# A change to a kernel

A Trainium2 kernel in Tile for eight cores. Each change is traced through the code before it is run; then its result is given, and at the end why.

## The inputs

From the reference program:

~~~python
kernel_name = 'mk_seq_preln_d1_jaxref_r8_117a78'
~~~

The reference program's inputs, by name, type and shape, before any split over the cores:

~~~text
L0_attn_x: bfloat16 [4, 512, 128]
L0_attn_ln_gamma: bfloat16 [128]
L0_attn_ln_beta: bfloat16 [128]
L0_attn_in_proj_w: bfloat16 [512, 128]
L0_attn_conv_w: bfloat16 [256, 4]
L0_attn_conv_b: bfloat16 [256]
L0_attn_x_proj_w: bfloat16 [40, 256]
L0_attn_dt_proj_w: bfloat16 [256, 8]
L0_attn_dt_proj_b: bfloat16 [256]
L0_attn_A_log: bfloat16 [256, 16]
L0_attn_D: bfloat16 [256]
L0_attn_out_proj_w: bfloat16 [128, 256]
L0_ffn_centroids: bfloat16 [8, 128]
L0_ffn_ln_g: bfloat16 [8, 128]
L0_ffn_ln_b: bfloat16 [8, 128]
L0_ffn_w1: bfloat16 [8, 512, 128]
L0_ffn_b1: bfloat16 [8, 512]
L0_ffn_w2: bfloat16 [8, 128, 512]
L0_ffn_b2: bfloat16 [8, 128]
~~~

## The kernel

This version passes the check below. Lines that stand in the diff are not repeated here, as marked.

~~~python
import concourse.bass as bass
import concourse.tile as tile
from concourse import mybir
AF = mybir.ActivationFunctionType
ALU = mybir.AluOpType
BF = mybir.dt.bfloat16
FH = mybir.dt.float16
F32 = mybir.dt.float32
PSUM = bass.MemoryType.PSUM
ALLC = ("core_a", "core_b", "hbm")
CHUNKS = [256, 256]
L = 512
NE = 4
def input_shard_spec():
    return {
        "L0_attn_x": (("core_b", "hbm"), None, None),
        "L0_attn_dt_proj_w": ("core_a", None),
        "L0_attn_dt_proj_b": ("core_a",),
        "L0_attn_A_log": ("core_a", None),
        "L0_attn_D": ("core_a",),
        "L0_ffn_w1": (ALLC, None, None),
        "L0_ffn_b1": (ALLC, None),
        "L0_ffn_w2": (ALLC, None, None),
        "L0_ffn_ln_g": (ALLC, None),
        "L0_ffn_ln_b": (ALLC, None),
    }
def col(ap):
    return ap.unsqueeze(1)
def kernel(tc, ins, outs):
    nc = tc.nc
    out = outs[0]
    I = {k.replace("L0_attn_", "").replace("L0_ffn_", ""): v for k, v in ins.items()}
    V, S, G, P, Y = nc.vector, nc.scalar, nc.gpsimd, nc.tensor, nc.sync
    offs = [sum(CHUNKS[:i]) for i in range(len(CHUNKS))]
    NCH = len(CHUNKS)
    with tc.tile_pool(name="w", bufs=1) as w, \
# ... lines 37 to 48 stand in the diff
        V.memset(idb[:], 1.0)
        wrm = sb([128, 512], BF, "wrm")
        V.memset(wrm[:], 0.0)
        xt = sb([128, 4, 128], BF, "xt")
        xsrc = I["x"][0].rearrange("(t p) d -> p t d", p=128)
        win = sb([128, 4, 128], BF, "win")
        cw = sb([128, 2, 4], BF, "cw")
        cb = sb([128, 2], BF, "cb")
        gb = sb([128, 2], BF, "gb")
        Al = sb([128, 16], BF, "Al")
        tD = sb([128, 2], BF, "tD")
        dtw = sb([128, 8], BF, "dtw")
        xpH = sb([128, 2, 256], BF, "xpH")
        xpD = sb([8, 256], BF, "xpD")
        w1n = sb([128, 4, 128], BF, "w1n")
        w2n = sb([128, 512], BF, "w2n")
        s3 = sb([128, 6], BF, "s3")
        opn = sb([128, 256], BF, "opn")
        cn = sb([8, 128], BF, "cn")
# ... lines 68 to 79 stand in the diff
        Y.dma_start(xpH[:, 1, :], I["x_proj_w"][24:40, :].unsqueeze(0).to_broadcast([8, 16, 256]))
        Y.dma_start(dtw[:], I["dt_proj_w"][:, :])
        Y.dma_start(xpD[:], I["x_proj_w"][0:8, :])
        Y.dma_start(cb[:], I["conv_b"].rearrange("(h p) -> p h", p=128))
        Y.dma_start(tD[:, 0:1], col(I["dt_proj_b"][:]))
        Y.dma_start(tD[:, 1:2], col(I["D"][:]))
        Y.dma_start(w1n[:], I["w1"][0].rearrange("(t p) d -> p t d", p=128))
        Y.dma_start(w2n[:], I["w2"][0])
        Y.dma_start(s3[:, 0:1], col(I["ln_g"][0]))
        Y.dma_start(s3[:, 1:2], col(I["ln_b"][0]))
        Y.dma_start(s3[:, 2:6], I["b1"][0].rearrange("(t p) -> p t", p=128))
        Y.dma_start(opn[:], I["out_proj_w"][:, :])
        Y.dma_start(cn[:], I["centroids"][:, :])
        Y.dma_start(b2r[:], I["b2"][:, :])
        hv = V.partition_id() // 4
        hp = P.partition_id() // 4
        eps = sb([128, 2], F32, "eps")
        V.memset(eps[:, 0:1], 1e-5)
        V.memset(eps[:, 1:2], 1e-10)
        idh = sb([128, 128], FH, "idh")
        V.tensor_copy(idh[:], idb[:])
        Z = sb([128, 248], FH, "Z")
        V.memset(Z[:], 0.0)
        V.memset(Z[:, 120:128], 1.0)
        G.affine_select(Z[:, 120:128], Z[:, 120:128], pattern=[[-16, 8]], compare_op=ALU.is_ge, fill=0.0, base=0,
                        channel_multiplier=1)
        G.affine_select(Z[:, 120:128], Z[:, 120:128], pattern=[[16, 8]], compare_op=ALU.is_ge, fill=0.0, base=15,
                        channel_multiplier=-1)
        hT = sb([128, L + 3], FH, "hT")
        V.memset(hT[:, 0:3], 0.0)
        yr = [sb([128, 8, c // 8], FH, f"yr{i}") for i, c in enumerate(CHUNKS)]
        fall = [sb([c // 2, 8, 128], BF, f"fall{i}") for i, c in enumerate(CHUNKS)]
        rr = [sb([128, 8, c // 8], FH, f"rr{i}") for i, c in enumerate(CHUNKS)]
        Wall = sb([128, 8, 1028], BF, "Wall")
        with tc.collective(replica_groups=[list(range(8))],
                           shared_outs=[Wall[:]] + [t[:] for t in rr] + [t[:] for t in yr] + [t[:] for t in fall],
                           sems=1 + 3 * NCH) as cc:
            def send(i, dst, src, **kw):
# ... lines 118 to 124 stand in the diff
            dg = sb([128, 2, 4, 128], BF, "dg")
            Wk = sb([128, 2, 4, 128], FH, "Wk")
            for hh in range(2):
                G.tensor_tensor(dg[:, hh], idb[:].unsqueeze(1).to_broadcast([128, 4, 128]),
                                cw[:, hh].unsqueeze(2).to_broadcast([128, 4, 128]), ALU.mult)
            st = sb([128, 4, 6], F32, "st")
            mv = sb([128, 4, 2], F32, "mv")
            for t in range(4):
                V.bn_stats(st[:, t, :], xt[:, t, :])
            for t in range(4):
                V.bn_aggr(mv[:, t, :], st[:, t, :])
# ... lines 136 to 178 stand in the diff
            V.tensor_copy(xpT[:], px4[:])
            cbf = sb([128, 2], F32, "cbf")
# ... lines 181 to 217 stand in the diff
            rid = sb([128, 144], FH, "rid")
            oT = sb([128, 2, 144], FH, "oT")
            V.bn_stats(cst[:, 0:6], cn[:])
            V.bn_aggr(cst[:, 6:8], cst[:, 0:6])
            V.tensor_scalar(cf[:], cn[:], cst[:, 6:7], None, ALU.subtract)
# ... lines 223 to 261 stand in the diff
            def prep_r():
                S.activation(rT[:], pr[:], AF.Copy)
                for c in range(NCH):
                    c0, n = offs[c], CHUNKS[c]
                    send(1 + 2 * NCH + c, rr[c][:], rT[:, c0:c0 + n].rearrange("p (s f) -> p s f", s=8),
                         rearrange="R p S f -> S p R f")
            s3f = sb([128, 6], F32, "s3f")
# ... lines 269 to 302 stand in the diff
                                 rhs=rid[:, 128 + 8 * k:136 + 8 * k], start=(k == 0), stop=(k == 1))
                V.tensor_scalar(oT[:, :, 128:136], pm2[:], 64.0, None, ALU.mult)
# ... lines 305 to 311 stand in the diff
            hs, yz, yps, pas = {}, {}, {}, {}
            seq = []
# ... lines 314 to 344 stand in the diff
                c, g0, per = seq[i]
                n, c0 = CHUNKS[c], offs[c]
                if g0 == 0:
                    hs[c] = kp.tile([128, 16, n], FH, name=f"hs{c}", tag="hs")
# ... lines 349 to 357 stand in the diff
            def ysum():
                i, hC = ylast.pop(0)
# ... lines 360 to 368 stand in the diff
                             stop=(g == 15))
            def gate(c):
                n, c0 = CHUNKS[c], offs[c]
                yz[c] = kp.tile([128, n], FH, name="yz", tag="yz")
                V.tensor_tensor(yz[c][:], yps[c][:], zs[:, c0:c0 + n], ALU.mult)
            def exchange(c):
                send(1 + c, yr[c][:], yz[c][:].rearrange("p (s f) -> p s f", s=8), rearrange="R p S f -> S p R f")
            def post(c):
                n, c0 = CHUNKS[c], offs[c]
                T, F = n // 2, n // 8
                d = {}
                N = min(512, 8 * T)
                last = c == NCH - 1
                def t_(shape, dt, name):
# ... lines 383 to 389 stand in the diff
                    P.matmul(px1[:, 128:136], lhsT=lr, rhs=rid[:, 136:144], start=False, stop=False)
                    for hh in range(2):
                        P.matmul(px1[:], lhsT=lts[hh], rhs=oT[:, hh, 0:136], start=False, stop=False)
                        P.matmul(px1[:, 128:136], lhsT=lts[hh], rhs=oT[:, hh, 136:144], start=False, stop=(hh == 1))
                def s_stats():
                    px1 = d["px1"]
                    s = t_([T, 48], F32, "ss")
                    V.bn_stats(s[:, 0:6], px1[:, 0:128])
                    V.bn_aggr(s[:, 6:8], s[:, 0:6])
                    S.activation(s[:, 16:17], s[:, 7:8], AF.Ln, bias=eps[0:T, 1:2], scale=1.0 + 1e-5)
                    S.activation(s[:, 17:18], s[:, 7:8], AF.Ln, bias=eps[0:T, 0:1])
                    S.activation(s[:, 18:20], s[:, 16:18], AF.Exp, scale=-0.5)
                    V.max(s[:, 8:16], px1[:, 128:136])
                    oh = t_([T, 8], BF, "oh")
                    V.tensor_scalar(oh[:], px1[:, 128:136], s[:, 8:9], None, ALU.is_equal)
                    D = t_([T, 8, T], BF, "D")
                    def mkD(eng, e0, e1):
                        eng.tensor_tensor(D[:, e0:e1], idb[0:T, 0:T].unsqueeze(1).to_broadcast([T, e1 - e0, T]),
                                          oh[:, e0:e1].unsqueeze(2).to_broadcast([T, e1 - e0, T]), ALU.mult)
                    if last:
                        mkD(G, 5, 8)
                        mkD(V, 0, 5)
                        warm(7)
                    else:
                        mkD(G, 0, 8)
                def s_mask():
                    px1, s, oh, D = d["px1"], d["ss"], d["oh"], d["D"]
# ... lines 417 to 448 stand in the diff
                    V.tensor_scalar(gt[:], oh[:], s[:, 23:24], None, ALU.mult)
                    V.tensor_scalar(s[:, 24:25], s[:, 19:20], 1.0, None, ALU.add)
                    V.scalar_tensor_tensor(s[:, 25:26], s[:, 6:7], -1.0, s[:, 19:20], ALU.mult, ALU.mult)
# ... lines 452 to 473 stand in the diff
                def s_out():
                    fin = t_([T, 128], BF, "fin")
                    V.tensor_tensor(fin[:], d["pf"][:], d["base"][:], ALU.add)
                    send(1 + NCH + c, fall[c][:], fin[:], repeat="R p f -> S p R f")
                    for b in range(4):
                        (Y if b < 2 or not last else S).dma_start(out[b, c0:c0 + n, :].rearrange("(r f) d -> f r d", r=8),
                                                      fall[c][b * F:(b + 1) * F])
                return [s_proj, s_stats, s_mask, s_l1, s_l2, s_sel, s_out]
            NS = len(seq)
# ... lines 483 to 504 stand in the diff
                    while ylast:
                        ysum()
                    gate(c)
                    exchange(c)
                    if c == 0:
                        pass
                    pending += post(c)
                    skip = 1
                    continue
                for f in todo.get(i, []):
                    f()
                if c == 1 and i == firstof[1]:
                    prep_b()
                if pending and i > firstof[c]:
                    pending.pop(0)()
            warm(7)
            while pending:
                pending.pop(0)()
~~~

## The check

Each version is built for the chip and then run in the instruction-level simulator with its race detector on. The run must end, and the outputs must be finite and agree with the reference within bounds. A version can fail by a data race, a semaphore race, a deadlock, NaN or inf, wrong values, a read of memory that it has not written, or a refusal by the build. The simulator fills memory that was never written with NaN and refuses most reads of bytes that still belong to an earlier tile. Tile gives a tile its slot at its first write; tiles of one tag take their slots in the order in which the code first writes them, while other ready work may be reordered; a deadlock over slots is found when the kernel is built. The race detector takes semaphore waits and drains, with what follows from them, as order. Queue order serves between TensorE's matmuls and transposes, except in the row-tile case below; on another engine it does not order a compute instruction's write after an earlier compute instruction's read, whatever the distance. It also counts as data races, when nothing orders them, two engines on one PSUM bank and 32-partition quadrant, reads included; two matmuls from different row tiles of one tiling mode into one bank and quadrant; and two Pool instructions in which different Q7 cores both read or both write the same 16 partitions, the cores being counted from each operand's start partition. A wait on an engine's compute instruction covers its earlier compute instructions. Most reads of SBUF or PSUM bytes last written under another tensor's name are refused, padding included.

## Change 1, to the kernel above

~~~diff
--- before.py
+++ after.py
@@ -37,12 +37,8 @@
             tc.tile_pool(name="k", bufs=2) as kp, \
             tc.tile_pool(name="ps", bufs=1, space=PSUM) as pp, \
             tc.manual_schedule():
-        def psA(shape, dt=F32):
-            return pp.tile(shape, dt, name="pa", tag="a", bufs=3)
-        def psM(shape, dt=F32):
-            return pp.tile(shape, dt, name="pm", tag="m", bufs=3)
-        def psB(shape, dt=F32):
-            return pp.tile(shape, dt, name="pb", tag="b", bufs=1)
+        def ps(shape, dt=F32):
+            return pp.tile(shape, dt, name="pm", tag="m", bufs=8)
         def sb(shape, dt, name):
             return w.tile(shape, dt, name=name)
         idb = sb([128, 128], BF, "idb")
@@ -68,12 +64,13 @@
         b2r = sb([8, 128], BF, "b2r")
         Y.dma_start(xt[:, 0:2], xsrc[:, 0:2])
         S.dma_start(xt[:, 2:4], xsrc[:, 2:4])
+        S.preload_act_table_set("natural_log_exp_and_others")
         Y.dma_start(cw[:], I["conv_w"].rearrange("(h p) k -> p h k", p=128))
-        S.dma_start(win[:], I["in_proj_w"].rearrange("(t p) d -> p t d", p=128))
-        S.dma_start(gb[:, 0:1], col(I["ln_gamma"][:]))
-        S.dma_start(gb[:, 1:2], col(I["ln_beta"][:]))
-        S.preload_act_table_set("natural_log_exp_and_others")
-        Y.dma_start(Al[:], I["A_log"][:, :])
+        Y.dma_start(win[:], I["in_proj_w"].rearrange("(t p) d -> p t d", p=128))
+        Y.dma_start(gb[:, 0:1], col(I["ln_gamma"][:]))
+        Y.dma_start(gb[:, 1:2], col(I["ln_beta"][:]))
+        with nc.allow_non_contiguous_dma(reason="small transposed table"):
+            Y.dma_start(Al[:], I["A_log"].rearrange("(g j) s -> (j s) g", j=8))
         G.affine_select(idb[:], idb[:], pattern=[[-1, 128]], compare_op=ALU.is_equal, fill=0.0, base=0,
                         channel_multiplier=1)
         Y.dma_start(xpH[:, 0, :], I["x_proj_w"][8:24, :].unsqueeze(0).to_broadcast([8, 16, 256]))
@@ -118,7 +115,7 @@
                 n = cc.remote_dma_broadcast_einops(dst, src, remote_sem=cc.sems[i], **kw)
                 cc.wait_inc(cc.sems[i], n, acquire=[dst])
             def warm(n):
-                pw = psB([128, 512])
+                pw = ps([128, 512])
                 for _ in range(n):
                     P.matmul(pw[:], lhsT=wrm[:, 0:128], rhs=wrm[:], start=True, stop=True)
             warm(8)
@@ -136,43 +133,40 @@
             lv = sb([128, 2, 4], F32, "lv")
             rs = sb([128, 2, 4], F32, "rs")
             Ae = sb([128, 16], F32, "Ae")
-            S.activation(Ae[:], Al[:], AF.Exp)
             S.activation(lv[:, 0, :], mv[:, :, 1], AF.Ln, bias=eps[:, 1:2], scale=1.0 + 1e-5)
             S.activation(rs[:, 0, :], lv[:, 0, :], AF.Exp, scale=-0.5)
             S.activation(lv[:, 1, :], mv[:, :, 1], AF.Ln, bias=eps[:, 0:1])
             S.activation(rs[:, 1, :], lv[:, 1, :], AF.Exp, scale=-0.5)
+            S.activation(Ae[:], Al[:], AF.Exp)
             S.preload_act_table_set("silu_and_others")
             gbf = sb([128, 2], F32, "gbf")
             V.tensor_copy(gbf[:], gb[:])
-            Ab = sb([128, 16], BF, "Ab")
-            V.tensor_scalar(Ab[:], Ae[:], -1.0, None, ALU.mult)
-            wzn = sb([128, 128], BF, "wzn")
-            V.tensor_copy(wzn[:], win[:, bass.ds(hv + 2, 1), :].rearrange("p a b -> p (a b)"))
             hk = sb([128, 4, 128], FH, "hk")
             for t in range(4):
                 V.tensor_scalar(hk[:, t, :], xt[:, t, :], mv[:, t, 0:1], rs[:, 0, t:t + 1], ALU.subtract, ALU.mult)
+            wzn = sb([128, 128], BF, "wzn")
+            V.tensor_copy(wzn[:], win[:, bass.ds(hv + 2, 1), :].rearrange("p a b -> p (a b)"))
             pk = []
             for hh in range(2):
-                pk.append(psM([128, 512]))
+                pk.append(ps([128, 512]))
                 P.matmul(pk[hh][:], lhsT=win[:, hh, :], rhs=dg[:, hh].rearrange("p a b -> p (a b)"), start=True, stop=True)
-            pz = psM([128, 128], BF)
-            P.transpose(pz[:], wzn[:], idb[:])
-            pT = psA([128, 512], FH)
+            pd = ps([8, 128], BF)
+            P.transpose(pd[:], dtw[:], idb[:])
+            pT = ps([128, 512], FH)
             for t in range(4):
                 P.transpose(pT[:, t * 128:(t + 1) * 128], hk[:, t, :], idh[:])
-            wz = sb([128, 128], BF, "wz")
-            S.activation(Wk[:, 0].rearrange("p a b -> p (a b)"), pk[0][:], AF.Copy)
-            S.activation(wz[:], pz[:], AF.Copy)
-            V.tensor_scalar(hT[:, 3:3 + 256], pT[:, 0:256], gbf[:, 0:1], gbf[:, 1:2], ALU.mult, ALU.add)
-            S.activation(hT[:, 3 + 256:], pT[:, 256:512], AF.Identity, scale=gbf[:, 0:1], bias=gbf[:, 1:2])
-            V.tensor_copy(Wk[:, 1].rearrange("p a b -> p (a b)"), pk[1][:])
-            pd = psM([8, 128], BF)
-            P.transpose(pd[:], dtw[:], idb[:])
-            dtwT = sb([8, 128], BF, "dtwT")
-            px4 = psM([128, 4, 128], BF)
+            pz = ps([128, 128], BF)
+            P.transpose(pz[:], wzn[:], idb[:])
+            px4 = ps([128, 4, 128], BF)
             for k in range(2):
                 for hh in range(2):
                     P.transpose(px4[:, k * 2 + hh, :], xpH[:, k, hh * 128:hh * 128 + 128], idb[:])
+            wz = sb([128, 128], BF, "wz")
+            S.activation(Wk[:, 0].rearrange("p a b -> p (a b)"), pk[0][:], AF.Copy)
+            V.tensor_scalar(hT[:, 3:], pT[:], gbf[:, 0:1], gbf[:, 1:2], ALU.mult, ALU.add)
+            V.tensor_copy(wz[:], pz[:])
+            V.tensor_copy(Wk[:, 1].rearrange("p a b -> p (a b)"), pk[1][:])
+            dtwT = sb([8, 128], BF, "dtwT")
             xpT = sb([128, 4, 128], BF, "xpT")
             Wdt = sb([128, 2, 128], FH, "Wdt")
             V.tensor_copy(dtwT[:], pd[:])
@@ -181,37 +175,33 @@
             V.tensor_copy(cbf[:], cb[:])
             xc = sb([128, 2, L], FH, "xc")
             zs = sb([128, L], FH, "zs")
-            pzz = psA([128, L])
-            P.matmul(pzz[:], lhsT=wz[:], rhs=hT[:, 3:], start=True, stop=True)
-            S.activation(zs[:], pzz[:], AF.Silu)
             for hh in range(2):
-                px = psA([128, L])
+                px = ps([128, L])
                 for k in range(4):
                     P.matmul(px[:], lhsT=Wk[:, hh, k, :], rhs=hT[:, k:k + L], start=(k == 0), stop=(k == 3))
                 S.activation(xc[:, hh, :], px[:], AF.Silu, bias=cbf[:, hh:hh + 1])
                 if hh == 0:
-                    pw = psM([128, 2, 128])
+                    pzz = ps([128, L])
+                    P.matmul(pzz[:], lhsT=wz[:], rhs=hT[:, 3:], start=True, stop=True)
+                    S.activation(zs[:], pzz[:], AF.Silu)
+                    pw = ps([128, 2, 128])
                     for k in range(2):
                         P.matmul(pw[:, k, :], lhsT=xpD[:, k * 128:k * 128 + 128], rhs=dtwT[:], start=True, stop=True)
                     V.tensor_copy(Wdt[:], pw[:])
             S.preload_act_table_set("softplus")
-            selA = sb([128, 16, 8, 16], BF, "selA")
             selE = sb([128, NE, 8, 16], FH, "selE")
-            if NE:
-                G.tensor_copy(selE[:].rearrange("p g j s -> p (g j) s"),
-                              idb[:, 0:8 * NE].unsqueeze(2).to_broadcast([128, 8 * NE, 16]))
-            for q in range(4):
-                G.tensor_tensor(selA[:, 4 * q:4 * q + 4].rearrange("p g j s -> p (g j) s"),
-                                idb[:, 32 * q:32 * q + 32].unsqueeze(2).to_broadcast([128, 32, 16]),
-                                Ab[:].unsqueeze(1).to_broadcast([128, 32, 16]), ALU.mult)
+            G.tensor_copy(selE[:].rearrange("p g j s -> p (g j) s"),
+                          idb[:, 0:8 * NE].unsqueeze(2).to_broadcast([128, 8 * NE, 16]))
+            Asc = sb([128, 16], F32, "Asc")
+            G.tensor_scalar(Asc[:], Ae[:], -1.0, None, ALU.mult)
             tDf = sb([128, 2], F32, "tDf")
             V.tensor_copy(tDf[:], tD[:])
             dD = sb([128, 128], FH, "dD")
             V.tensor_scalar(dD[:], idh[:], tDf[:, 1:2], 1.0 / 64, ALU.mult, ALU.mult)
             rk = sb([128, 4, 128], FH, "rk")
             for t in range(4):
-                V.tensor_scalar(rk[:, t, :], xt[:, t, :], mv[:, t, 0:1], rs[:, 1, t:t + 1], ALU.subtract, ALU.mult)
-            V.tensor_tensor(rk[:], rk[:], xt[:], ALU.add)
+                G.tensor_scalar(rk[:, t, :], xt[:, t, :], mv[:, t, 0:1], rs[:, 1, t:t + 1], ALU.subtract, ALU.mult)
+            G.tensor_tensor(rk[:], rk[:], xt[:], ALU.add)
             cf = sb([8, 128], F32, "cf")
             cst = sb([8, 8], F32, "cst")
             ch = sb([8, 2, 128], FH, "ch")
@@ -223,39 +213,39 @@
             V.tensor_copy(ch[:, 0, :], cf[:])
             V.tensor_tensor(ch[:, 1, :], cf[:], ch[:, 0, :], ALU.subtract)
             V.tensor_copy(rid[:, 0:128], idh[:])
-            pdt = psM([128, L])
-            pBC = psB([128, 2, L])
-            pB, pC = pBC[:, 0, :], pBC[:, 1, :]
+            pB = ps([128, L])
+            pC = ps([128, L])
+            pdt = ps([128, L])
             for hh in range(2):
                 P.matmul(pdt[:], lhsT=Wdt[:, hh, :], rhs=xc[:, hh, :], start=(hh == 0), stop=(hh == 1))
             for k, pbc in ((0, pB), (1, pC)):
                 for hh in range(2):
-                    P.matmul(pbc, lhsT=xpT[:, 2 * k + hh, :], rhs=xc[:, hh, :], start=(hh == 0), stop=(hh == 1))
+                    P.matmul(pbc[:], lhsT=xpT[:, 2 * k + hh, :], rhs=xc[:, hh, :], start=(hh == 0), stop=(hh == 1))
             Bs = sb([128, L], FH, "Bs")
             Cs = sb([128, L], FH, "Cs")
-            sp = sb([128, L], F32, "sp")
-            dth = sb([128, 2, L], BF, "dth")
-            du = sb([128, L], FH, "du")
+            pk_ = [sb([128, 3 * n // 2], F32, f"pk{c}") for c, n in enumerate(CHUNKS)]
+            dts = [pk_[c][:, 0:n] for c, n in enumerate(CHUNKS)]
+            dus = [pk_[c][:, n:3 * n // 2].bitcast(FH) for c, n in enumerate(CHUNKS)]
+            dth = sb([128, 2, CHUNKS[0]], BF, "dth")
+            dub = [sb([128, 16, 3 * n // 2], F32, f"dub{c}") for c, n in enumerate(CHUNKS)]
+            n0 = CHUNKS[0]
             for c in range(NCH):
+                S.activation(dts[c], pdt[:, offs[c]:offs[c] + CHUNKS[c]], AF.Softplus, bias=tDf[:, 0:1])
+            S.preload_act_table_set("natural_log_exp_and_others")
+            def make_du(c):
                 sl = slice(offs[c], offs[c] + CHUNKS[c])
-                S.activation(sp[:, sl], pdt[:, sl], AF.Softplus, bias=tDf[:, 0:1])
-            S.preload_act_table_set("natural_log_exp_and_others")
-            def after_dt(c):
-                sl = slice(offs[c], offs[c] + CHUNKS[c])
-                V.scalar_tensor_tensor(du[:, sl], sp[:, sl], 0.125,
+                V.scalar_tensor_tensor(dus[c], dts[c], 0.125,
                                        xc[:, bass.ds(hv, 1), sl].rearrange("p a b -> p (a b)"), ALU.mult, ALU.mult)
-                V.tensor_copy(dth[:, 0, sl], sp[:, sl])
-                V.tensor_tensor(dth[:, 1, sl], sp[:, sl], dth[:, 0, sl], ALU.subtract)
-                V.tensor_scalar(Bs[:, sl], pBC[:, 0, sl], 0.125, None, ALU.mult)
-            after_dt(0)
-            dub = sb([128, 16, L], FH, "dub")
             def spread(c):
-                c0, n = offs[c], CHUNKS[c]
+                n = CHUNKS[c]
                 for g in range(NE if c == 0 else 0, 16):
-                    (S if c == 0 and g in (NE + 1, NE + 3) else Y).dma_start(dub[:, g, c0:c0 + n],
-                                du[8 * g:8 * g + 8, c0:c0 + n].unsqueeze(1).to_broadcast([8, 16, n]))
+                    Y.dma_start(dub[c][:, g, :], pk_[c][8 * g:8 * g + 8, :].unsqueeze(1).to_broadcast([8, 16, 3 * n // 2]))
+            V.tensor_scalar(Bs[:], pB[:], 0.125, None, ALU.mult)
+            make_du(0)
             spread(0)
-            pr = psM([128, 512], FH)
+            V.tensor_copy(dth[:, 0, :], dts[0])
+            V.tensor_tensor(dth[:, 1, :], dts[0], dth[:, 0, :], ALU.subtract)
+            pr = ps([128, 512], FH)
             for t in range(4):
                 P.transpose(pr[:, t * 128:(t + 1) * 128], rk[:, t, :], idh[:])
             rT = sb([128, 512], FH, "rT")
@@ -269,34 +259,34 @@
             pay = sb([128, 1028], BF, "pay")
             w1T = sb([128, 512], BF, "w1T")
             def prep_w1():
-                p1 = psM([128, 512], BF)
+                p1 = ps([128, 512], BF)
                 for t in range(4):
                     P.transpose(p1[:, t * 128:(t + 1) * 128], w1n[:, t, :], idb[:])
                 G.tensor_copy(s3f[:], s3[:])
                 S.activation(w1T[:], p1[:], AF.Copy)
                 S.activation(pay[:, 0:512], p1[:], AF.Copy, scale=s3f[:, 0:1])
             def prep_w2():
-                p2 = psM([128, 512], BF)
+                p2 = ps([128, 512], BF)
                 for t in range(4):
                     P.transpose(p2[:, t * 128:(t + 1) * 128], w2n[:, t * 128:(t + 1) * 128], idb[:])
                 S.activation(pay[:, 512:1024], p2[:], AF.Copy)
-                p3 = psM([128, 4])
+                p3 = ps([128, 4])
                 for t in range(4):
                     P.matmul(p3[:, t:t + 1], lhsT=w1T[:, t * 128:(t + 1) * 128], rhs=s3[:, 1:2], start=True, stop=True)
                 V.tensor_tensor(pay[:, 1024:1028], p3[:], s3f[:, 2:6], ALU.add)
             def send_w():
                 send(0, Wall[:], pay[:], repeat="R p f -> S p R f")
             def prep_o():
-                pcc = psM([128, 2, 8], FH)
+                pcc = ps([128, 2, 8], FH)
                 for k in range(2):
                     P.transpose(pcc[:, k, :], ch[:, k, :], idh[0:8, 0:8])
                 S.activation(rid[:, 128:144], pcc[:].rearrange("p a b -> p (a b)"), AF.Copy)
-                po = psM([128, 2, 128], BF)
+                po = ps([128, 2, 128], BF)
                 for hh in range(2):
                     P.transpose(po[:, hh, :], opn[:, hh * 128:(hh + 1) * 128], idb[:])
                 S.activation(oT[:, :, 0:128], po[:], AF.Copy, scale=64.0)
             def prep_m():
-                pm2 = psM([128, 2, 8])
+                pm2 = ps([128, 2, 8])
                 for hh in range(2):
                     for k in range(2):
                         P.matmul(pm2[:, hh, :], lhsT=opn[:, hh * 128:(hh + 1) * 128],
@@ -305,7 +295,7 @@
                 V.scalar_tensor_tensor(oT[:, :, 136:144], pm2[:], 64.0, oT[:, :, 128:136], ALU.mult, ALU.subtract)
             bT = sb([8, 4, 128], BF, "bT")
             def prep_b():
-                pb = psM([8, 4, 128], BF)
+                pb = ps([8, 4, 128], BF)
                 for t in range(4):
                     P.transpose(pb[:, t, :], Wall[:, :, 1024 + t], idb[:])
                 S.activation(bT[:], pb[:], AF.Copy)
@@ -314,31 +304,34 @@
             for c in range(NCH):
                 per = 512 // CHUNKS[c]
                 seq += [(c, g0, per) for g0 in range(0, 16, per)]
+            bts = {}
             def decay(i):
                 c, g0, per = seq[i]
                 n, c0 = CHUNKS[c], offs[c]
-                pa = psA([128, per * n])
+                a = kp.tile([128, per, n], F32, name="aa", tag="aa", bufs=5)
+                if c == 0 and g0 < NE:
+                    pe = ps([128, per, n])
+                    for j in range(per):
+                        for k in range(2):
+                            P.matmul(pe[:, j, :], lhsT=selE[:, g0 + j].rearrange("p j s -> p (j s)"),
+                                     rhs=dth[:, k, :], start=(k == 0), stop=(k == 1))
                 for j in range(per):
-                    for k in range(2):
-                        P.matmul(pa[:, j * n:(j + 1) * n], lhsT=selA[:, g0 + j].rearrange("p j s -> p (j s)"),
-                                 rhs=dth[:, k, c0:c0 + n], start=(k == 0), stop=(k == 1))
-                S.activation(pa[:], pa[:], AF.Exp)
-                pas[i] = pa
-            bts = {}
+                    src = pe[:, j, :] if c == 0 and g0 < NE else dub[c][:, g0 + j, 0:n]
+                    S.activation(a[:, j, :], src, AF.Exp, scale=Asc[:, g0 + j:g0 + j + 1])
+                pas[i] = a
             def inputs_b(i):
                 c, g0, per = seq[i]
                 n, c0 = CHUNKS[c], offs[c]
-                b = kp.tile([128, per, n], F32, name="bb", tag="bb", bufs=4)
+                b = kp.tile([128, per, n], F32, name="bb", tag="bb", bufs=5)
+                Bb = Bs[:, c0:c0 + n].unsqueeze(1).to_broadcast([128, per, n])
                 if c == 0 and g0 < NE:
-                    pe = psM([128, per * n])
+                    pe = ps([128, per, n])
                     for j in range(per):
-                        P.matmul(pe[:, j * n:(j + 1) * n], lhsT=selE[:, g0 + j].rearrange("p j s -> p (j s)"),
-                                 rhs=du[:, c0:c0 + n], start=True, stop=True)
-                    V.tensor_tensor(b[:], pe[:].rearrange("p (a b) -> p a b", a=per),
-                                    Bs[:, c0:c0 + n].unsqueeze(1).to_broadcast([128, per, n]), ALU.mult)
+                        P.matmul(pe[:, j, :], lhsT=selE[:, g0 + j].rearrange("p j s -> p (j s)"),
+                                 rhs=dus[0], start=True, stop=True)
+                    V.tensor_tensor(b[:], pe[:], Bb, ALU.mult)
                 else:
-                    G.tensor_tensor(b[:], dub[:, g0:g0 + per, c0:c0 + n],
-                                    Bs[:, c0:c0 + n].unsqueeze(1).to_broadcast([128, per, n]), ALU.mult)
+                    G.tensor_tensor(b[:], dub[c][:, g0:g0 + per, n:3 * n // 2].bitcast(FH), Bb, ALU.mult)
                 bts[i] = b
             ylast = []
             def scans(i):
@@ -349,9 +342,9 @@
                 for j in range(per):
                     g = g0 + j
                     init = 0.0 if c == 0 else hs[c - 1][:, g, CHUNKS[c - 1] - 1:CHUNKS[c - 1]]
-                    V.tensor_tensor_scan(hs[c][:, g, :], pas[i][:, j * n:(j + 1) * n], bts[i][:, j, :], init,
+                    V.tensor_tensor_scan(hs[c][:, g, :], pas[i][:, j, :], bts[i][:, j, :], init,
                                          ALU.mult, ALU.add)
-                hC = kp.tile([128, per, n], FH, name="hC", tag="hC", bufs=3)
+                hC = kp.tile([128, per, n], FH, name="hC", tag="hC", bufs=6)
                 V.tensor_tensor(hC[:], hs[c][:, g0:g0 + per, :],
                                 Cs[:, c0:c0 + n].unsqueeze(1).to_broadcast([128, per, n]), ALU.mult)
                 ylast.append((i, hC))
@@ -360,9 +353,11 @@
                 c, g0, per = seq[i]
                 n, c0 = CHUNKS[c], offs[c]
                 if g0 == 0:
-                    yps[c] = psM([128, n])
+                    yps[c] = ps([128, n])
                     P.matmul(yps[c][:], lhsT=dD[:], rhs=xc[:, bass.ds(hp, 1), c0:c0 + n], start=True, stop=False)
-                P.matmul(yps[c][:], lhsT=wrm[:, 0:128], rhs=wrm[:, 0:n], start=False, stop=False)
+                if c == NCH - 1 and g0 >= 10:
+                    for _ in range(2):
+                        P.matmul(yps[c][:], lhsT=wrm[:, 0:128], rhs=wrm[:, 0:n], start=False, stop=False)
                 for j in range(per):
                     g = g0 + j
                     P.matmul(yps[c][:], lhsT=Z[:, 120 - 8 * g:248 - 8 * g], rhs=hC[:, j, :], start=False,
@@ -383,7 +378,7 @@
                     d[name] = kp.tile(shape, dt, name=name, tag=name)
                     return d[name]
                 def s_proj():
-                    px1 = d["px1"] = psM([T, 136])
+                    px1 = d["px1"] = ps([T, 136])
                     lts = [yr[c][:, 4 * hh:4 * hh + 4, :].rearrange("p b f -> p (b f)") for hh in range(2)]
                     lr = rr[c][:, 0:4, :].rearrange("p b f -> p (b f)")
                     P.matmul(px1[:], lhsT=lr, rhs=rid[:, 0:136], start=True, stop=False)
@@ -417,32 +412,35 @@
                     xh = t_([T, 128], BF, "xh")
                     V.tensor_scalar(xh[:], px1[:, 0:128], s[:, 6:7], s[:, 18:19], ALU.subtract, ALU.mult)
                     V.tensor_scalar(s[:, 20:21], s[:, 8:9], s[:, 19:20], -80.0, ALU.mult, ALU.max)
-                    po_ = psM([8, T], BF)
+                    po_ = ps([8, T], BF)
                     P.transpose(po_[:], oh[:], idb[0:T, 0:T])
                     ohT = t_([8, T], BF, "ohT")
                     V.tensor_copy(ohT[:], po_[:])
-                    pxm = psB([128, 8 * T])
-                    for k in range(8 * T // N):
-                        P.matmul(pxm[:, k * N:(k + 1) * N], lhsT=xh[:],
-                                 rhs=D[:].rearrange("p e t -> p (e t)")[:, k * N:(k + 1) * N], start=True, stop=True)
                     S.activation(s[:, 21:22], s[:, 20:21], AF.Exp, scale=-1.0)
                     xm = t_([128, 8 * T], BF, "xm")
                     for k in range(8 * T // N):
+                        pxm = ps([128, N])
+                        P.matmul(pxm[:], lhsT=xh[:],
+                                 rhs=D[:].rearrange("p e t -> p (e t)")[:, k * N:(k + 1) * N], start=True, stop=True)
                         if last and k:
-                            V.tensor_copy(xm[:, k * N:(k + 1) * N], pxm[:, k * N:(k + 1) * N])
+                            V.tensor_copy(xm[:, k * N:(k + 1) * N], pxm[:])
                         else:
-                            S.activation(xm[:, k * N:(k + 1) * N], pxm[:, k * N:(k + 1) * N], AF.Copy)
+                            S.activation(xm[:, k * N:(k + 1) * N], pxm[:], AF.Copy)
                 def s_l1():
                     s, oh, xm, ohT, px1 = d["ss"], d["oh"], d["xm"], d["ohT"], d["px1"]
-                    ph = psM([128, 4, T])
+                    phs = [ps([128, 2, T]) for _ in range(2)]
                     hr = t_([128, 4, T], BF, "hr")
                     for t in range(4):
-                        P.matmul(ph[:, t, :], lhsT=bT[:, t, :], rhs=ohT[:], start=True, stop=False)
-                        for e in range(8):
-                            P.matmul(ph[:, t, :], lhsT=Wall[:, e, t * 128:(t + 1) * 128],
-                                     rhs=xm[:, e * T:(e + 1) * T], start=False, stop=(e == 7))
-                        if t % 2:
-                            S.activation(hr[:, t - 1:t + 1], ph[:, t - 1:t + 1], AF.Relu)
+                        P.matmul(phs[t // 2][:, t % 2, :], lhsT=bT[:, t, :], rhs=ohT[:], start=(t % 2 == 0), stop=False,
+                                 skip_group_check=True)
+                    for k in range(2):
+                        for t in range(4):
+                            for e in range(4 * k, 4 * k + 4):
+                                P.matmul(phs[t // 2][:, t % 2, :], lhsT=Wall[:, e, t * 128:(t + 1) * 128],
+                                         rhs=xm[:, e * T:(e + 1) * T], start=False, stop=(e == 7 and t % 2 == 1),
+                                         skip_group_check=True)
+                            if k and t % 2:
+                                S.activation(hr[:, t - 1:t + 1], phs[t // 2][:], AF.Relu)
                     V.tensor_scalar(s[:, 22:23], s[:, 21:22], 1.0, None, ALU.add)
                     V.reciprocal(s[:, 23:24], s[:, 22:23])
                     gt = t_([T, 8], BF, "gt")
@@ -452,22 +450,24 @@
                     base = t_([T, 128], F32, "base")
                     S.activation(base[:], px1[:, 0:128], AF.Identity, scale=s[:, 24:25], bias=s[:, 25:26])
                 def s_l2():
-                    pg = psM([8, T], BF)
+                    pg = ps([8, T], BF)
                     P.transpose(pg[:], d["gt"][:], idb[0:T, 0:T])
                     gtT = t_([8, T], BF, "gtT")
                     V.tensor_copy(gtT[:], pg[:])
-                    po2 = d["po2"] = psB([T, 8, 128])
+                    d["po2"] = []
                     for k in range(2):
+                        po2 = ps([T, 4, 128])
+                        d["po2"].append(po2)
                         for t in range(4):
-                            P.matmul(po2[:, 4 * k:4 * k + 4, :], lhsT=d["hr"][:, t, :],
+                            P.matmul(po2[:], lhsT=d["hr"][:, t, :],
                                      rhs=Wall[:, 4 * k:4 * k + 4, 512 + t * 128:640 + t * 128], start=(t == 0),
                                      stop=(t == 3))
                 def s_sel():
                     sel = t_([T, 8, 128], BF, "sel")
-                    pf = d["pf"] = psM([T, 128])
+                    pf = d["pf"] = ps([T, 128])
                     P.matmul(pf[:], lhsT=d["gtT"][:], rhs=b2r[:], start=True, stop=False)
                     for k in range(2):
-                        V.tensor_tensor(sel[:, 4 * k:4 * k + 4], d["po2"][:, 4 * k:4 * k + 4],
+                        V.tensor_tensor(sel[:, 4 * k:4 * k + 4], d["po2"][k][:],
                                         d["gt"][:, 4 * k:4 * k + 4].unsqueeze(2).to_broadcast([T, 4, 128]), ALU.mult)
                         for e in range(4 * k, 4 * k + 4):
                             P.matmul(pf[:], lhsT=idb[0:T, 0:T], rhs=sel[:, e, :], start=False, stop=(e == 7))
@@ -483,22 +483,20 @@
             todo = {1: [prep_r], 2: [prep_w1], 3: [prep_w2], 4: [send_w, prep_o], 5: [prep_m]}
             pending = []
             firstof = {c: min(i for i, q in enumerate(seq) if q[0] == c) for c in range(NCH)}
-            for i in range(2):
-                decay(i)
-            for i in range(2):
-                inputs_b(i)
-            sl0 = slice(0, CHUNKS[0])
-            V.tensor_copy(Cs[:, sl0], pBC[:, 1, sl0])
-            after_dt(1)
-            spread(1)
-            V.tensor_copy(Cs[:, CHUNKS[0]:], pBC[:, 1, CHUNKS[0]:])
+            inputs_b(0)
+            decay(0)
+            V.tensor_copy(Cs[:], pC[:])
+            inputs_b(1)
+            decay(1)
             for i in range(NS):
                 c, g0, per = seq[i]
                 if i + 2 < NS:
+                    inputs_b(i + 2)
                     decay(i + 2)
-                    if not (i + 2 < NE // seq[0][2]):
-                        inputs_b(i + 2)
                 scans(i)
+                if i == 1:
+                    make_du(1)
+                    spread(1)
                 if i and seq[i][0] == seq[i - 1][0] and len(ylast) > 1:
                     ysum()
                 if i + 1 == NS or seq[i + 1][0] != c:
~~~

### Trace

**Step 1. Hunks in order.**
- Pools: `psA`/`psM`/`psB` (3, 3 and 1 slots) become one `ps`, tag "m", `bufs=8`.
- Loads: `win` and `gb` move to `Y`. `Al` is loaded transposed as (j s) × g.
- `warm` uses `ps`.
- Front: the `Ae` Exp moves later, `Ab` goes, `hT` is written by one Vector instruction, transposes are reordered.
- Middle: `pzz` goes inside the `hh` loop, `selA` goes, `Asc` is added, `rk` moves to Pool.
- dt: `pk_[c]` packs dt (F32) with du (FH). `dub[c]` grows to 384 F32 per g. `dth` keeps only chunk 0. `pB` and `pC` are split.
- prep functions: tag only.
- decay/inputs_b: decay goes to SBUF tile `aa`, 5 slots; `bb` gets 5 slots.
- scans and ysum: `pas` is indexed by j, `hC` gets 6 slots, zero matmuls are fewer.
- post: `pxm` and `po2` are split by bank; `ph` becomes `phs` with new start flags.
- Driver: `Cs` is copied whole; `make_du(1)` and `spread(1)` come after `scans(1)`.

**Step 2. PSUM size.** Does every `ps` tile fit one bank? The largest are F32: `[128, 512]`, `[T, 4, 128]` with T=128, `[128, per, n]` = 2·256. Each is 2048 bytes. Eight slots of 2 KiB are the 16 KiB per partition that the Trainium skill's PSUM page gives. No other PSUM pool is printed after the change.

**Step 3. Can slots deadlock?** The question is whether eight tiles can be held by readers that come later in the code than the next first write.
- Front: `pk[0]`, `pk[1]`, `pd`, `pT`, `pz`, `px4` are six, plus the warm tile, which nothing reads. All are read before the `px` loop.
- dt phase: `pdt`, `pB`, `pC`, `pr`. `pr` lives until `prep_r` at i=1 and `pC` until the `Cs` copy. Then come `pe` of `inputs_b(0)` and of `decay(0)`, each read inside its own function. At most four or so must be held.
- Main loop: `yps[0]` is held across `prep_w1`, `prep_w2`, `prep_o`, `prep_m`, each with at most two tiles.
- Chunk 1: `yps[1]`, `px1`, two `phs`, or `pg`, two `po2`, `pf`. `px1` ends with `base` in `s_l1`. At most about five.

A long-held tile would matter under a strict ring. The earlier three-slot tag held `yps[0]` across `p1`, `p2`, `p3`, `pcc`, so slots are taken as they come free. Every release needed comes earlier in the code than the write that waits for it.

**Step 4. `Al` layout.** `"(g j) s -> (j s) g"` with j=8: element (8g+j)·16+s = 128g + (16j+s). So (j s) merges at step 1 with count 128, and g has step 128 and count 16. `selE[:, g]` sends dt row 8g+j to output partition 16j+s, and `dub` copies `pk_[c][8 * g:8 * g + 8]` sixteen times per row, the same order. `Asc[:, g]` then holds -exp(A_log) for that (8g+j, s). The layouts match. There are 2048 two-byte runs over 16 engines, far below 65,535 each.

**Step 5. `pk_` and `dub` bytes.** n=256: F32 columns 0:256 hold dt, 256:384 hold 128 F32 = 256 FH of du. Softplus writes `dts` for both chunks; `make_du(0)` writes `dus[0]` before `spread(0)`, so the source is complete. For chunk 0, g=0..3 of `dub[0]` stay unwritten. Are they read? i=0,1 have g0=0,2 < NE and take `pe` in both functions. i=2 has g0=4 and reads g=4,5, written. i=7 reads 14,15. For chunk 1, i=8 is first reached as i+2 at i=6; `spread(1)` is issued at i=1 for all sixteen g. The view `n:3n//2` bitcast to FH gives [128, 2, 256], matching `Bb`. It is a view of the same tile.

**Step 6. Space.** `dub` goes from 16384 to 2·16·384·4 = 49152 bytes; `aa` adds 5·2048, `bb` 2048, `hC` 3072, `pk_` 3072; `selA` frees 4096, `sp` and `du` 3072, `dth` 1024. Growth is about 42 KiB. The large printed items (`Wall` 16 KiB, `hs` 16 KiB, `dub` 48 KiB, `aa` and `bb` 20 KiB, and two slots each of `D`, `xm`, `sel` at 2 KiB) leave the sum well below 208 KiB.

**Step 7. Decay numerics and operands.** i=0: `pe[:, j, :]` gets two matmuls, k=0 start and k=1 stop. j=1's start clears the bank's bits, but j=0 is finished and its data stays. lhsT is FH and rhs is BF; the kernel already mixes these (`wz` BF with `hT` FH), and the selector's 1.0 is exact. dt is restored from the hi and lo halves. ScalarE reads PSUM or SBUF and writes `aa` F32 with a `[128,1]` F32 scale. exp(-exp(A)·dt) equals the old product. `scans` reads `pas[i][:, j, :]` and `bts[i][:, j, :]`, both SBUF and at partition 0. `dth` has 256 columns and is used only for chunk 0. i, i+1 and i+2 are live against five slots.

**Step 8. Activation tables.** `Ae` Exp still precedes the silu preload. `zs` and both `xc` Silu precede the softplus preload. Both Softplus calls precede the exp preload, and every decay follows it.

**Step 9. Pool.** `rk` has SBUF inputs xt, mv, rs and an FH output, all from partition 0, so each core stays on its own 16 partitions. `Asc` is likewise SBUF. The add after the four subtracts stays in those partitions too, and Tile orders the dependency. No Pool instruction touches PSUM.

**Step 10. `phs` flags.** Bank 0: t=0 `start=True` clears the whole bank's bits and writes columns 0:128. t=1 `start=False` meets clear bits in columns 128:256 and overwrites, as the PSUM page's first idiom for shared banks requires (disjoint columns, first_mm once). Bank 1 is alike with t=2, 3. Then k=0 adds e=0..3 for all t and k=1 adds e=4..7. At k=1, t=1, `hr[:, 0:2]` reads bank 0: t=0 finished just before, t=1 has e=7. The PE then works in bank 1 while ScalarE reads bank 0, so no bank is shared. Stop on t=0 is never set, but last_mm has no effect on the data, and `skip_group_check=True` is passed.

**Step 11. `pxm`, `po2`, ysum.** For `last`, `xm` is copied by ScalarE from one bank and by VectorE from another, into disjoint columns. `po2[k]` is a whole bank with start at t=0, and `s_sel` indexes `d["po2"][k]`. The zero matmuls into `yps[1]` come at g0>=10, after `dD` started the group, and add zero.

**Step 12. Names and `Cs`, `Bs`.** `after_dt`, `pBC`, `Ab`, `sp` and `du` have no printed use left. `Bs` is written before `inputs_b(0)`, and `Cs` before `scans(0)`. `make_du(1)` reads `dts[1]` and `xc`, both finished. `win` and `gb` are still loaded before their first readers.

**Step 13. Weighing.** No step reached a fault. The riskiest new access is the `dub[c]` read, closed by `spread` covering g from NE with `c == 0 and g0 < NE` selecting `pe`. The `phs` bits are second, closed by `start=(t % 2 == 0)`. What remains is builder acceptance of the bitcast slices and the group-check flag. The forecast is a pass.

Verdict before the run: it passes the check (chance of passing: 84 in 100).

### Result

The version passed the check.

## Why change 1 passed

A near version produced NaN or inf:

~~~text
concourse.bass_interp.WorkerFailure: Worker process crashed during simulation: 1 (exit code 1), 2 (exit code 1), 3 (exit code 1), 4 (exit code 1), 5 (exit code 1), 6 (exit code 1), 7 (exit code 1), 8 (exit code 1)
Worker 1 raised bass_rust.NonfiniteError: pk0_304 has 1104 nan elements, 1.123046875%
(The other workers' errors are in this exception's `raised`, and on stderr.)
~~~

From that version to this one:

~~~diff
--- before.py
+++ after.py
@@ -224,9 +224,9 @@
             Bs = sb([128, L], FH, "Bs")
             Cs = sb([128, L], FH, "Cs")
-            pk_ = [sb([128, 3 * n], FH, f"pk{c}") for c, n in enumerate(CHUNKS)]
-            dts = [pk_[c][:, 0:2 * n].bitcast(F32) for c, n in enumerate(CHUNKS)]
-            dus = [pk_[c][:, 2 * n:3 * n] for c, n in enumerate(CHUNKS)]
+            pk_ = [sb([128, 3 * n // 2], F32, f"pk{c}") for c, n in enumerate(CHUNKS)]
+            dts = [pk_[c][:, 0:n] for c, n in enumerate(CHUNKS)]
+            dus = [pk_[c][:, n:3 * n // 2].bitcast(FH) for c, n in enumerate(CHUNKS)]
             dth = sb([128, 2, CHUNKS[0]], BF, "dth")
-            dub = [sb([128, 16, 3 * n], FH, f"dub{c}") for c, n in enumerate(CHUNKS)]
+            dub = [sb([128, 16, 3 * n // 2], F32, f"dub{c}") for c, n in enumerate(CHUNKS)]
             n0 = CHUNKS[0]
             for c in range(NCH):
@@ -240,5 +240,5 @@
                 n = CHUNKS[c]
                 for g in range(NE if c == 0 else 0, 16):
-                    Y.dma_start(dub[c][:, g, :], pk_[c][8 * g:8 * g + 8, :].unsqueeze(1).to_broadcast([8, 16, 3 * n]))
+                    Y.dma_start(dub[c][:, g, :], pk_[c][8 * g:8 * g + 8, :].unsqueeze(1).to_broadcast([8, 16, 3 * n // 2]))
             V.tensor_scalar(Bs[:], pB[:], 0.125, None, ALU.mult)
             make_du(0)
@@ -317,5 +317,5 @@
                                      rhs=dth[:, k, :], start=(k == 0), stop=(k == 1))
                 for j in range(per):
-                    src = pe[:, j, :] if c == 0 and g0 < NE else dub[c][:, g0 + j, 0:2 * n].bitcast(F32)
+                    src = pe[:, j, :] if c == 0 and g0 < NE else dub[c][:, g0 + j, 0:n]
                     S.activation(a[:, j, :], src, AF.Exp, scale=Asc[:, g0 + j:g0 + j + 1])
                 pas[i] = a
@@ -332,5 +332,5 @@
                     V.tensor_tensor(b[:], pe[:], Bb, ALU.mult)
                 else:
-                    G.tensor_tensor(b[:], dub[c][:, g0:g0 + per, 2 * n:3 * n], Bb, ALU.mult)
+                    G.tensor_tensor(b[:], dub[c][:, g0:g0 + per, n:3 * n // 2].bitcast(FH), Bb, ALU.mult)
                 bts[i] = b
             ylast = []
@@ -432,10 +432,12 @@
                     hr = t_([128, 4, T], BF, "hr")
                     for t in range(4):
-                        P.matmul(phs[t // 2][:, t % 2, :], lhsT=bT[:, t, :], rhs=ohT[:], start=True, stop=False)
+                        P.matmul(phs[t // 2][:, t % 2, :], lhsT=bT[:, t, :], rhs=ohT[:], start=(t % 2 == 0), stop=False,
+                                 skip_group_check=True)
                     for k in range(2):
                         for t in range(4):
                             for e in range(4 * k, 4 * k + 4):
                                 P.matmul(phs[t // 2][:, t % 2, :], lhsT=Wall[:, e, t * 128:(t + 1) * 128],
-                                         rhs=xm[:, e * T:(e + 1) * T], start=False, stop=(e == 7))
+                                         rhs=xm[:, e * T:(e + 1) * T], start=False, stop=(e == 7 and t % 2 == 1),
+                                         skip_group_check=True)
                             if k and t % 2:
                                 S.activation(hr[:, t - 1:t + 1], phs[t // 2][:], AF.Relu)
~~~

The easiest place to break is the packed tile that carries dt and du through one DMA. The near version declared `pk_` as FH, `[128, 3 * n]`, with dt an F32 bitcast inside. Its message gives `pk0_304` 1104 NaN elements, 1.123046875%. With n=256 that tile has 128·768 = 98304 FH elements, as does one broadcast source `[8, 16, 768]` in `spread`, and 1104/98304 is exactly that share, so the count is over the declared FH type.

dt itself need not be NaN: the low half of a finite F32 can have all five fp16 exponent bits set. The message names the tile, not the instruction. The only printed read of dt's bytes as FH is the `dma_start` in `spread`, and 1104 = 16·69 fits its sixteen copies of each row. The kept version computes the same dt as F32 and passes, so dt is finite.

The kept line is `sb([128, 3 * n // 2], F32, f"pk{c}")`. Under F32, dt is read as itself. A pair of du halves is non-finite only if the upper half's fp16 exponent bits are all ones, which finite du never has. `dub` is retyped alike and du read through `.bitcast(FH)`.

A second difference is not run in the near version, which stopped first: `start=True` for every t. By the PSUM page, t=1 clears the bank's bits, so t=0's next matmul overwrites its `bT` term; likewise t=3 against t=2. `start=(t % 2 == 0)` prevents that. That the finite check goes by the dtype of the view through which an operand is read is settled from the simulator's source; the DMA in `spread` takes no bitcast, so there it is the declared type, and the message's count and the retyping that passed agree; the flag rule is from the skill page.

The trace in hindsight. The forecast was right. Step 10 decided one real risk: it works out the `phs` bits and why `start=(t % 2 == 0)` keeps t=0's bias term. Step 5 reached the packed tile but closed it on sizes and writers; it never asked how the checker reads dt bytes through the view of the DMA in `spread`, which takes no bitcast and so has the tile's declared type; that is what broke the near version. Step 3's view that slots are taken as they come free rested on an inference about the builder; the pass settles that this build finds no deadlock. It also settles step 13's open doubts, that the builder accepts the bitcast slices and `skip_group_check=True`. What a chip does with these is not run.

To carry over. When a change packs F32 and fp16 data into one tile for a single DMA, check that what each instruction or DMA reads is finite in the dtype of the view it reads through, which is the tile's declared dtype where the read takes no bitcast. When two accumulating groups interleave in one PSUM bank and quadrant, check that only the first matmul there has the start flag and that the groups use disjoint columns, or (on trn2) that the region is memset to 0 first and no matmul there has the flag.
